# A change to a kernel

A Trainium2 kernel in raw Bass. Each change is traced through the code before it is run; then its result is given, and at the end why.

## The inputs

From the reference program:

~~~python
kernel_name = 'mk_prb_d2_jaxref_r8_7497d0'
~~~

The reference program's inputs, by name, type and shape:

~~~text
L0_attn_x: float32 [1, 2048, 128]
L0_attn_wq: float32 [1024, 128]
L0_attn_w_kv_down: float32 [64, 128]
L0_attn_w_k_up: float32 [1024, 64]
L0_attn_w_v_up: float32 [1024, 64]
L0_attn_wo: float32 [128, 1024]
L0_ffn_weight: float32 [128, 128]
L0_ffn_ln_gamma: float32 [128]
L0_ffn_ln_beta: float32 [128]
L1_attn_q_weight: float32 [128, 16, 8]
L1_attn_v_weight: float32 [128, 16, 8]
L1_attn_out_w: float32 [128, 128]
L1_attn_out_b: float32 [128]
L1_ffn_cn_w1: float32 [128, 128]
L1_ffn_cn_b1: float32 [128]
L1_ffn_cn_w2: float32 [128, 64]
L1_ffn_cn_b2: float32 [64]
L1_ffn_cn_w3: float32 [64, 32]
L1_ffn_cn_b3: float32 [32]
L1_ffn_cn_w4: float32 [32, 1]
L1_ffn_cn_b4: float32 [1]
L1_ffn_gc_w1: float32 [128, 64]
L1_ffn_gc_b1: float32 [64]
L1_ffn_gc_w2: float32 [64, 32]
L1_ffn_gc_b2: float32 [32]
L1_ffn_gc_w3: float32 [32, 1]
L1_ffn_gc_b3: float32 [1]
L1_ffn_adaptive_range: float32 [1]
~~~

## The kernel

This version passes the check below. Parts that the changes do not touch are left out, as marked.

~~~python
from contextlib import ExitStack
import concourse.bass as bass
from concourse import mybir
F32 = mybir.dt.float32
BF16 = mybir.dt.bfloat16
F16 = mybir.dt.float16
I32 = mybir.dt.int32
ALU = mybir.AluOpType
ACT = mybir.ActivationFunctionType
AX = mybir.AxisListType
P = 128
S = 2048
D = 128
H = 16
HD = 64
L = 64
PAIRS = H // 2
CH = 512
NCH = S // CH
NT = S // P
UNITS = sum((4 * c + 4) // 2 for c in range(NCH))
LAG = 2
HIGH_LAG = 4
PBUF = 4
MSHIFT = 2048.0
NEG = -1.0e30
LN_EPS, FFN_EPS, EPS, QB = 1e-5, 1e-3, 1e-5, 128.0
UNIT = [(c, k) for c in range(NCH) for k in range(0, 4 * c + 4, 2)]
CHUNK_END = {u: c for u, (c, k) in enumerate(UNIT) if k == 4 * c + 2}
PIECES = [(t, k, min(CH, (t + 1) * P - k)) for t in range(NT) for k in range(0, (t + 1) * P, CH)]
MAXES = len(PIECES)
PER_SLOT = 2
AHEAD = 12
ROPES = 4 * NCH
ROPE_FIRST = 2
SLOTS = 2 * UNITS
CHUNK_MAXED = {max(p for p, (t, _, _) in enumerate(PIECES) if t // 4 == c): c for c in range(NCH)}
def works_of_slot(w, more):
    def pieces(w):
        e, p = divmod((w + AHEAD) * PER_SLOT, MAXES)
        return [(e, p + j) for j in range(PER_SLOT)] if e < 2 or more else []
    first, second, last = [], [], []
    for e, p in pieces(w - 1):
        if p in CHUNK_MAXED:
            first.append(("mrow", CHUNK_MAXED[p], e))
    for (e, p), place in zip(pieces(w), (first, second)):
        place.append(("max", p, e))
    if more and 0 <= w - ROPE_FIRST < ROPES:
        second.append(("rope", w - ROPE_FIRST, 2))
    for lag, kind in ((1, "sum"), (2, "out")):
        e, u = divmod(w - lag, UNITS)
        if e >= 0 and u in CHUNK_END:
            last.append((kind, CHUNK_END[u], e))
    if w == SLOTS - 1:
        last += [("sum", NCH - 1, 1), ("out", NCH - 1, 1)]
    return first, second, last
def plan(first, more):
    n, slots = first, []
    for w in range(SLOTS):
        places = []
        for place in works_of_slot(w, more):
            places.append([(*use, n + j) for j, use in enumerate(place)])
            n += len(place)
        slots.append(places)
    return slots, n
PROLOGUE = [("rope", r) for r in range(ROPES)]
for _p in range(AHEAD * PER_SLOT):
    PROLOGUE += [("max", _p)] + ([("mrow", CHUNK_MAXED[_p])] if _p in CHUNK_MAXED else [])
PROLOGUE.pop()
BODY, _end = plan(len(PROLOGUE), True)
PER_PAIR = _end - len(PROLOGUE)
assert PER_PAIR % 2 == 0
LAST, _ = plan(len(PROLOGUE), False)
def build(nc, x, wqT, wqpT, wkT, wkpT, wv, woT, mats, cols, rows, cosT, sinT, out):
    with ExitStack() as ctx:
        def sb(name, shape, dt=F32):
            return ctx.enter_context(nc.sbuf_tensor(name, shape, dt))
        def ps(name, shape):
            return ctx.enter_context(nc.psum_tensor(name, shape, F32))
        def sem(name):
            return ctx.enter_context(nc.semaphore(name))
        ST = ps("ST", [P, 2, 2, CH])
        WK = ps("WK", [P, 2, CH])
        OU = ps("OU", [P, CH])
        RS = ps("RS", [P, CH])
        X = sb("X", [P, NT, D])
        XN = sb("XN", [P, NT, D])
        ACC = sb("ACC", [P, NT, D])
        XNT = sb("XNT", [P, S])
        XH = sb("XH", [P, S], F16)
        XL = sb("XL", [P, S], F16)
        LT = sb("LT", [P, S], F16)
        LS = sb("LS", [P, NT, 2, L], F16)
        COS = sb("COS", [P, S])
        SIN = sb("SIN", [P, S])
        WQH = sb("WQH", [P, 2, H * HD], F16)
        WQL = sb("WQL", [P, 2, H * HD], F16)
        WKH = sb("WKH", [P, 2, H * HD], F16)
        WKL = sb("WKL", [P, 2, H * HD], F16)
        GG = sb("GG", [P, H * D])
        MA = sb("MA", [P, mats.shape[1]])
        CO = sb("CO", [P, cols.shape[1]])
        RW = sb("RW", [1, rows.shape[1]])
        QS = sb("QS", [P, 2, S], F16)
        QM = sb("QM", [HD + 1, 2, S], F16)
        KK = sb("KK", [P, 2, S], F16)
        KL = sb("KL", [HD + 1, 2, S], F16)
        SG = sb("SG", [P, 4, S], F16)
        RA = sb("RA", [P, 2, CH])
        RB = sb("RB", [P, 2, CH])
        PR = sb("PR", [P, PBUF, 2, CH])
        PL = sb("PL", [P, PBUF, 2, CH], F16)
        OS = sb("OS", [P, 2, CH])
        RSS = sb("RSS", [P, 2, CH])
        RL = sb("RL", [P, 2, 4])
        MP = sb("MP", [P, NT, 4])
        NM = sb("NM", [P, NT])
        MM = sb("MM", [P, 2, 4], F16)
        MT = sb("MT", [4, 2, P], F16)
        ST6 = sb("ST6", [P, NT, 6])
        MV = sb("MV", [P, NT, 2])
        SD = sb("SD", [P, NT])
        RD = sb("RD", [P, NT])
        AM = sb("AM", [P, 4])
        AMG = sb("AMG", [P, 4])
        EX = sb("EX", [P, 4])
        IV = sb("IV", [P, 4])
        SC = sb("SC", [P, 8])
        TC = sb("TC", [P, 16])
        ONE = sb("ONE", [P, 32], BF16)
        IDB = sb("IDB", [P, P], BF16)
        IDH = sb("IDH", [P, P], F16)
        MK = sb("MK", [P, 2, P], BF16)
        SEL = sb("SEL", [P, 1])
        EPSC = sb("EPSC", [P, 2])
        WT = sb("WT", [P, 2 * D])
        RAW = PR[:, :, :, :].rearrange("p b j n -> p (b j n)")
        WQ = RAW[:, 0:2 * H * HD].rearrange("p (a n) -> p a n", a=2)
        WKU = RAW[:, 2 * H * HD:4 * H * HD].rearrange("p (a n) -> p a n", a=2)
        WV = QS[0:HD, :, :].bitcast(F32).rearrange("p s n -> p (s n)").rearrange("p (h a l) -> p h a l", h=H, a=2)
        WO = KK[0:HD, :, :].bitcast(F32).rearrange("p s n -> p (s n)").rearrange("p (h m) -> p h m", h=H)
        Z = SG[:, 0:2, :].bitcast(F32).rearrange("p a n -> p (a n)").rearrange("p (t d) -> p t d", d=D)
        ZT = XNT
        PH = PR[:, :, :, :].bitcast(BF16).rearrange("p b j (n two) -> p b j n two", two=2)[:, :, :, :, 1]
        def mat(n, rows_=P, cols_=D):
            return MA[0:rows_, n * D:n * D + cols_]
# ... lines 147 to 154 left out
        xn_ready, xnt_ready = sem("xn_ready"), sem("xnt_ready")
        xt_copied = sem("xt_copied")
        split_ready, am_ready, amg_ready = sem("split_ready"), sem("am_ready"), sem("amg_ready")
        wd_ready = sem("wd_ready")
        latt_ready, latt_used = sem("latt_ready"), sem("latt_used")
        lats_ready, lats_used = sem("lats_ready"), sem("lats_used")
        gg_ready, gg_used = sem("gg_ready"), sem("gg_used")
        const_ready = sem("const_ready")
        z_ready, zt_ready, zt_copied = sem("z_ready"), sem("zt_ready"), sem("zt_copied")
        zmax_ready, zmaxg_ready, wf_ready = sem("zmax_ready"), sem("zmaxg_ready"), sem("wf_ready")
        ffn_ready = sem("ffn_ready")
        rope_ready, max_ready, mrow_ready = sem("rope_ready"), sem("max_ready"), sem("mrow_ready")
        sum_ready, out_ready = sem("sum_ready"), sem("out_ready")
        rope_copied, rope_product, rope_summed = sem("rope_copied"), sem("rope_product"), sem("rope_summed")
        high_ready, low_ready = sem("high_ready"), sem("low_ready")
        stacked = [sem("slot0_stacked"), sem("slot1_stacked")]
        piece_done, mneg_ready, mparts_ready = sem("piece_done"), sem("mneg_ready"), sem("mparts_ready")
        mt_copied, mrow_stacked = sem("mt_copied"), [sem("mrow_stacked0"), sem("mrow_stacked1")]
        scores_ready, probs_ready, low_probs = sem("scores_ready"), sem("probs_ready"), sem("low_probs")
        unit_summed, chunk_copied = sem("unit_summed"), sem("chunk_copied")
        rl_ready, acc_ready = sem("rl_ready"), sem("acc_ready")
        x1_stats, x1_std, x1n, x1t, x1t_copied = (sem("x1_stats"), sem("x1_std"), sem("x1n"), sem("x1t"),
                                                  sem("x1t_copied"))
        m1_ready, m1_copied = sem("m1_ready"), sem("m1_copied")
        gc_mm, gc_act, gc_done = sem("gc_mm"), sem("gc_act"), sem("gc_done")
        cn_mm, cn_act, cn_tw, cn_out = sem("cn_mm"), sem("cn_act"), sem("cn_twist"), sem("cn_out")
        y_ready, y_done, stored = sem("y_ready"), sem("y_done"), sem("stored")
        block = ctx.enter_context(nc.Block())
        def bank_of(n):
            return n % 2
        def bank_read(kind, a, e, i):
            if kind == "rope":
                return rope_copied, i * ROPES + a + 1
            if kind == "max":
                return piece_done, i * (2 * MAXES) + e * MAXES + a + 1
            chunks = i * (2 * NCH) + e * NCH + a
            if kind == "mrow":
                return mt_copied, chunks + 1
            return (rl_ready, chunks + 1) if kind == "sum" else (acc_ready, chunks + NCH + 1)
        @block.sync
        def _(sp):
            sp.dma_start(X[:, :, :], x.rearrange("(t p) d -> p t d", p=P)).then_inc(x_in, 16)
            sp.dma_start(MA[:, :], mats).then_inc(m_in, 16)
            sp.dma_start(CO[:, :], cols).then_inc(m_in, 16)
            sp.dma_start(RW[:, :], rows).then_inc(m_in, 16)
            sp.dma_start(WQ[:, 0, :], wqT).then_inc(w_in, 16)
            sp.dma_start(WQ[:, 1, :], wqpT).then_inc(w_in, 16)
            for half in range(2):
                sp.dma_start(WKU[half * L:half * L + L, 0, :], wkT).then_inc(w_in, 16)
                sp.dma_start(WKU[half * L:half * L + L, 1, :], wkpT).then_inc(w_in, 16)
            sp.dma_start(COS[:, :], cosT).then_inc(t_in, 16)
            sp.dma_start(SIN[:, :], sinT).then_inc(t_in, 16)
            for half in range(2):
                sp.dma_start(WV[:, :, half, :], wv.rearrange("(h d) l -> d h l", d=HD)).then_inc(g_in, 16)
            sp.dma_start(WO[:, :, :], woT.rearrange("(h d) m -> d h m", d=HD)).then_inc(g_in, 16)
            def stack(slot):
                q0 = slot * HD
                for dst, part in ((QS[0:HD, slot, :], 0), (QS[HD:P, slot, :], 1), (QM[0:HD, slot, :], 0),
                                  (KK[0:HD, slot, :], 2), (KK[HD:P, slot, :], 2), (KL[0:HD, slot, :], 3)):
                    sp.dma_start(dst, SG[q0:q0 + HD, part, :]).then_inc(stacked[slot], 16)
            def mrow(i, e, c):
                sp.wait_ge(mt_copied, i * (2 * NCH) + e * NCH + c + 1)
                sp.dma_start(QM[HD:HD + 1, e % 2, c * CH:(c + 1) * CH], MT[:, c % 2, :]).then_inc(mrow_stacked[c % 2], 16)
            sp.wait_ge(low_ready, 2 * NCH)
            sp.wait_ge(high_ready, 2 * NCH)
            stack(0)
            stack(1)
            mrow(0, 0, 0)
            mrow(0, 0, 1)
            def pair(i, more):
                for e, c in ((0, 2), (0, 3), (1, 0), (1, 1)):
                    mrow(i, e, c)
                if more:
                    sp.wait_ge(low_ready, i * (2 * NCH) + 4 * NCH)
                    sp.wait_ge(high_ready, i * (2 * NCH) + 4 * NCH)
                    sp.wait_ge(scores_ready, i * SLOTS + UNITS)
                    stack(0)
                for e, c in ((1, 2), (1, 3)) + (((2, 0), (2, 1)) if more else ()):
                    mrow(i, e, c)
                if more:
                    sp.wait_ge(scores_ready, i * SLOTS + SLOTS)
                    stack(1)
            with sp.Fori(0, PAIRS - 1) as i:
                pair(i, True)
            pair(PAIRS - 1, False)
            for c in range(NCH):
                sp.wait_ge(y_done, c + 1)
                sp.dma_start(out.rearrange("(t p) d -> p t d", p=P)[:, 4 * c:4 * c + 4, :],
                             X[:, 4 * c:4 * c + 4, :]).then_inc(stored, 16)
            sp.wait_ge(stored, 16 * NCH)
        @block.tensor
        def _(pe):
            def tile_T(src_tile, c, copied, n):
                bank = ST[:, c // 2, c % 2, :]
                for t in range(4):
                    mm = pe.transpose(bank[:, t * P:(t + 1) * P], src_tile(4 * c + t), mat(IDENT))
                mm.then_inc(n, 1)
            pe.wait_ge(m_in, 48)
            for c in range(NCH):
                pe.wait_ge(xn_ready, 4 * c + 4)
                tile_T(lambda t: XN[:, t, :], c, None, xnt_ready)
            pe.wait_ge(wd_ready, 1)
            for c in range(NCH):
                pe.wait_ge(xt_copied, c + 1)
                pe.wait_ge(split_ready, c + 1)
                pe.matmul(ST[:, c // 2, c % 2, :], WT[:, 0:P], XNT[:, c * CH:(c + 1) * CH],
                          start=True, stop=True).then_inc(latt_ready, 1)
            for g in range(2):
                for t in range(8):
                    mm = pe.matmul(WK[:, g, t * L:(t + 1) * L], XNT[:, (8 * g + t) * P:(8 * g + t + 1) * P],
                                   WT[:, 0:L], start=True, stop=True, skip_group_check=True)
                mm.then_inc(lats_ready, 1)
            pe.wait_ge(g_in, 48)
            for h in range(H):
                bank = (OU, RS)[h // 4 % 2]
                if h % 4 == 0 and h >= 8:
                    pe.wait_ge(gg_used, h // 4 - 1)
                mm = pe.matmul(bank[:, h % 4 * D:(h % 4 + 1) * D],
                               WV[:, h, :, :].rearrange("d a l -> d (a l)"), WO[:, h, :],
                               start=True, stop=True, skip_group_check=True)
                if h % 4 == 3:
                    mm.then_inc(gg_ready, 1)
            for c in range(NCH):
                pe.wait_ge(latt_used, c + 1)
                pe.wait_ge(z_ready, 4 * c + 4)
                tile_T(lambda t: Z[:, t, :], c, None, zt_ready)
            pe.wait_ge(wf_ready, 1)
            for c in range(NCH):
                pe.wait_ge(zt_copied, c + 1)
                for t in range(4):
                    mm = pe.matmul(ST[:, c // 2, c % 2, t * P:(t + 1) * P],
                                   ZT[:, (4 * c + t) * P:(4 * c + t + 1) * P], WT[:, P:2 * P],
                                   start=True, stop=True, skip_group_check=True)
                mm.then_inc(ffn_ready, 1)
            pe.wait_ge(acc_ready, NCH)
            pe.wait_ge(lats_used, 2)
            pe.wait_ge(gg_used, 4)
            pe.wait_ge(const_ready, 1)
            pe.sem_inc(unit_summed, PBUF)
            def rope(r, n, pair_):
                kind, c, swapped = r // (2 * NCH), r // 2 % NCH, r % 2
                bank = WK[:, bank_of(n), :]
                cs = slice(c * CH, (c + 1) * CH)
                def w(t):
                    return t[:, swapped, 0:P] if isinstance(pair_, int) and pair_ == 0 else t[:, swapped, bass.ds(pair_ * P, P)]
                if kind == 0:
                    pe.matmul(bank, w(WQH), XH[:, cs], start=True, stop=False)
                    pe.matmul(bank, w(WQH), XL[:, cs], start=False, stop=False)
                    mm = pe.matmul(bank, w(WQL), XH[:, cs], start=False, stop=True)
                else:
                    pe.matmul(bank, w(WKH), LT[:, cs], start=True, stop=False)
                    mm = pe.matmul(bank, w(WKL), LT[:, cs], start=False, stop=True)
                mm.then_inc(rope_ready, 1)
            def max_piece(p, n, slot):
                t, k, w = PIECES[p]
                bank = WK[:, bank_of(n), 0:w]
                diagonal = k + w == (t + 1) * P
                mm = pe.matmul(bank, QS[:, slot, t * P:(t + 1) * P], KK[:, slot, k:k + w],
                               start=True, stop=not diagonal)
                if diagonal:
                    mm = pe.matmul(WK[:, bank_of(n), w - P:w], IDB[:, :], MK[:, 0, :], start=False, stop=True)
                mm.then_inc(max_ready, 1)
            def mrow(c, n, chunks):
                pe.wait_ge(mparts_ready, chunks + 1)
                pe.transpose(WK[:, bank_of(n), :].bitcast(F16)[0:4, 0:P], MM[:, c % 2, :], IDH[:, :])\
                    .then_inc(mrow_ready, 1)
            def scores(g, j):
                slot, (c, k0) = g // UNITS % 2, UNIT[g % UNITS]
                for k in (k0 + j,):
                    n0 = max(0, k - 4 * c) * P
                    bank = ST[:, g % 2, j, n0:CH]
                    q = slice(c * CH + n0, (c + 1) * CH)
                    diagonal = k >= 4 * c
                    pe.matmul(bank, KK[:, slot, k * P:(k + 1) * P], QS[:, slot, q], start=True, stop=False)
                    mm = pe.matmul(bank, KL[:, slot, k * P:(k + 1) * P], QM[:, slot, q],
                                   start=False, stop=not diagonal)
                    if diagonal:
                        mm = pe.matmul(ST[:, g % 2, j, n0:n0 + P], IDB[:, :], MK[:, 1, :],
                                       start=False, stop=True)
                if j == 1:
                    mm.then_inc(scores_ready, 1)
            def values(g):
                c, k0 = UNIT[g % UNITS]
                b = g % PBUF
                n0 = [max(0, k0 + j - 4 * c) * P for j in range(2)]
                for j in range(2):
                    pe.matmul(OU[:, n0[j]:CH], LS[:, k0 + j, :, :].rearrange("p a l -> p (a l)"),
                              PH[:, b, j, n0[j]:CH], start=(k0 + j == 0), stop=False, skip_group_check=True)
                for j in range(2):
                    pe.matmul(OU[HD * j:HD * j + HD, n0[j]:CH], LS[:, k0 + j, 0, :], PL[:, b, j, n0[j]:CH],
                              start=False, stop=(k0 == 4 * c + 2), skip_group_check=True)
                for j in range(2):
                    row = 0 if c == 0 else 64 * j
                    for part, src in enumerate((PH, PL)):
                        mm = pe.matmul(RS[row + 32 * part:row + 32 * part + 32, n0[j]:CH], ONE[:, :],
                                       src[:, b, j, n0[j]:CH], start=(k0 == 0 and (j == 0 or c > 0)),
                                       stop=(k0 == 4 * c + 2), skip_group_check=True)
                mm.then_inc(unit_summed, 1)
            def sums(e, c, n):
                rows_ = HD if c == 0 else P
                for t in range(4):
                    mm = pe.matmul(WK[:, bank_of(n), t:t + 1], RSS[0:rows_, c % 2, t * P:(t + 1) * P],
                                   SEL[0:rows_, :], start=True, stop=True, skip_group_check=True)
                mm.then_inc(sum_ready, 1)
            def outs(e, c, n, i):
                g = (GG[:, bass.ds(i * (2 * D) + e * D, D)] if not isinstance(i, int)
                     else GG[:, (2 * i + e) * D:(2 * i + e + 1) * D])
                for t in range(4):
                    mm = pe.matmul(WK[:, bank_of(n), t * P:(t + 1) * P], OS[:, c % 2, t * P:(t + 1) * P], g,
                                   start=True, stop=True, skip_group_check=True)
                mm.then_inc(out_ready, 1)
            def pair(i, slots, more):
                units = i * SLOTS
                used = []
                def work(kind, a, e, n):
                    if len(used) < 2:
                        pe.wait_ge(acc_ready, i * (2 * NCH) + NCH)
                        pe.wait_ge(piece_done, i * (2 * MAXES) + AHEAD * PER_SLOT)
                    else:
                        pe.wait_ge(*bank_read(*used[-2], i))
                    used.append((kind, a, e))
                    if kind == "rope":
                        rope(a, n, i + 1)
                    elif kind == "mrow":
                        mrow(a, n, i * (2 * NCH) + e * NCH + a)
                    elif kind == "max":
                        if a == 0:
                            pe.wait_ge(stacked[e % 2], i * 96 + 96 * (e // 2 + 1))
                        max_piece(a, n, e % 2)
                    else:
                        pe.wait_ge(chunk_copied, i * (2 * NCH) + e * NCH + a + 1)
                        if kind == "sum":
                            sums(e, a, n)
                        else:
                            outs(e, a, n, i)
                for w, (first, second, last) in enumerate(slots):
                    e = w // UNITS
                    g = w + LAG
                    made = g < SLOTS or more
                    for use in first:
                        work(*use)
                    if made:
                        c, k0 = UNIT[g % UNITS]
                        if k0 == 0:
                            pe.wait_ge(mrow_stacked[c % 2], i * 64 + 32 * (g // UNITS) + 16 * (c // 2) + 16)
                        pe.wait_ge(probs_ready, units + g - 1)
                        scores(g, 0)
                    for use in second:
                        work(*use)
                    if made:
                        scores(g, 1)
                    c, k0 = UNIT[w % UNITS]
                    if w == 0:
                        pe.wait_ge(acc_ready, i * (2 * NCH) + NCH)
                    elif k0 == 0:
                        pe.wait_ge(chunk_copied, i * (2 * NCH) + e * NCH + c)
                    pe.wait_ge(low_probs, units + w + 1)
                    values(w)
                    for use in last:
                        work(*use)
            for n, (kind, a) in enumerate(PROLOGUE):
                if n >= 2:
                    was, b = PROLOGUE[n - 2]
                    pe.wait_ge({"rope": rope_product, "max": piece_done, "mrow": mt_copied}[was], b + 1)
                if kind == "rope":
                    rope(a, n, 0)
                elif kind == "max":
                    if a == 0:
                        pe.wait_ge(stacked[0], 96)
                    max_piece(a, n, 0)
                else:
                    mrow(a, n, a)
            pe.wait_ge(mrow_stacked[0], 16)
            for g in range(LAG):
                scores(g, 0)
                scores(g, 1)
            with pe.Fori(0, PAIRS - 1) as i:
                pair(i, BODY, True)
            pair(PAIRS - 1, LAST, False)
            pe.wait_ge(chunk_copied, H * NCH)
            pe.matmul(OU[:, 0:D], mat(V1), mat(Q1), start=True, stop=True).then_inc(m1_ready, 1)
            pe.wait_ge(m1_copied, 1)
            pe.matmul(OU[:, 0:D], WT[:, 0:D], mat(WO1T), start=True, stop=True).then_inc(m1_ready, 1)
            pe.wait_ge(m1_copied, 2)
            pe.matmul(OU[:, 0:D], mat(Q1T), WT[:, D:2 * D], start=True, stop=True).then_inc(m1_ready, 1)
            pe.wait_ge(probs_ready, H * UNITS)
            for c in range(NCH):
                pe.wait_ge(x1n, 4 * c + 4)
                tile_T(lambda t: XN[:, t, :], c, None, x1t)
            pe.wait_ge(gc_done, 1)
            pe.matmul(RS[0:64, 0:1], mat(GW1, P, 64), TC[:, 4:5], start=True, stop=True).then_inc(gc_mm, 1)
            pe.wait_ge(gc_act, 1)
            pe.matmul(RS[0:32, 0:1], mat(GW2, 64, 32), TC[0:64, 5:6], start=True, stop=True).then_inc(gc_mm, 1)
            pe.wait_ge(gc_act, 2)
            pe.matmul(RS[:, 0:1], mat(GW3, 32, P), TC[0:32, 6:7], start=True, stop=True).then_inc(gc_mm, 1)
            pe.wait_ge(gc_act, 3)
            for cyc in range(3):
                for c in range(NCH):
                    n = cyc * NCH + c
                    cs = slice(c * CH, (c + 1) * CH)
                    bank, twist = ST[:, c // 2, c % 2, :], WK[:, c % 2, :]
                    if cyc == 0:
                        pe.wait_ge(x1t_copied, 4)
                    else:
                        pe.wait_ge(cn_out, n - NCH + 1)
                    if cyc == 0 and c == 0:
                        pe.wait_ge(acc_ready, H * NCH + 4)
                    if n >= 2:
                        pe.wait_ge(cn_out, n - 1)
                    src = XNT if cyc == 0 else COS
                    pe.matmul(twist, mat(PERM), src[:, cs], start=True, stop=True)
                    pe.matmul(bank, mat(CW1), src[:, cs], start=True, stop=True).then_inc(cn_mm, 1)
                    pe.wait_ge(cn_act, 4 * n + 1)
                    pe.matmul(bank[0:64, :], mat(CW2, P, 64), RA[:, 0, :], start=True, stop=True)\
                        .then_inc(cn_mm, 1)
                    pe.wait_ge(cn_act, 4 * n + 2)
                    pe.matmul(bank[0:32, :], mat(CW3, 64, 32), RA[0:64, 1, :], start=True, stop=True)\
                        .then_inc(cn_mm, 1)
                    pe.wait_ge(cn_act, 4 * n + 3)
                    pe.matmul(bank, mat(CW4, 32, P), RB[0:32, 0, :], start=True, stop=True).then_inc(cn_mm, 1)
            pe.wait_ge(m1_copied, 3)
            for c in range(NCH):
                pe.wait_ge(cn_out, 2 * NCH + NCH)
                bank = ST[:, c // 2, c % 2, :]
                for t in range(4):
                    ts = slice((4 * c + t) * P, (4 * c + t + 1) * P)
                    o = bank[:, t * P:(t + 1) * P]
                    pe.matmul(o, XNT[:, ts], GG[:, 0:D], start=True, stop=False, skip_group_check=True)
                    pe.matmul(o, COS[:, ts], mat(IDENT), start=False, stop=False, skip_group_check=True)
                    mm = pe.matmul(o, RW[:, D:2 * D], RW[:, 0:D], start=False, stop=True, skip_group_check=True)
                mm.then_inc(y_ready, 1)
        @block.vector
        def _(v):
            chain = [0]
            def link(ins):
                chain[0] += 1
                ins.then_inc(dve, 1)
                v.wait_ge(dve, chain[0])
            def stats(src, eps_col, ready, std):
                for t in range(NT):
                    last = v.bn_stats(ST6[:, t, :], src[:, t, :])
                link(last)
                for t in range(NT):
                    last = v.bn_aggr(MV[:, t, :], ST6[:, t, :])
                last.then_inc(ready, 1)
                v.wait_ge(std, 1)
                link(v.reciprocal(RD[:, :], SD[:, :]))
# ... lines 502 to 594 left out
                v.wait_ge(ffn_ready, c + 1)
                v.scalar_tensor_tensor(out=ACC[:, 4 * c:4 * c + 4, :].rearrange("p t d -> p (t d)"),
                                       in0=ST[:, c // 2, c % 2, :], scalar=SC[:, 5:6],
                                       in1=X[:, 4 * c:4 * c + 4, :].rearrange("p t d -> p (t d)"),
                                       op0=ALU.mult, op1=ALU.add).then_inc(acc_ready, 1)
            v.wait_ge(t_in, 32)
            def max_of(p, n, h):
                t, k, w = PIECES[p]
                v.wait_ge(max_ready, h * MAXES + p + 1)
                v.tensor_reduce(MP[:, t, k // CH:k // CH + 1], WK[:, bank_of(n), 0:w], AX.X, ALU.max)\
                    .then_inc(piece_done, 1)
            def mneg(c, i, e):
                chunks = i * (2 * NCH) + e * NCH + c
                v.wait_ge(piece_done, (i * (2 * MAXES) + e * MAXES) + max(p for p, d in CHUNK_MAXED.items() if d == c) + 1)
                best = MP[:, 4 * c:4 * c + 4, 0]
                if c:
                    v.tensor_reduce(NM[:, 4 * c:4 * c + 4], MP[:, 4 * c:4 * c + 4, 0:c + 1], AX.X, ALU.max)\
                        .then_inc(mneg_ready, 1)
                    best = NM[:, 4 * c:4 * c + 4]
                    v.wait_ge(mneg_ready, i * (2 * NCH - 2) + e * (NCH - 1) + c)
                if not (isinstance(i, int) and i == 0 and e == 0 and c < 2):
                    v.wait_ge(mrow_ready, chunks - 1)
                v.tensor_scalar(MM[:, c % 2, :], best, -1.0 / MSHIFT, None, ALU.mult).then_inc(mparts_ready, 1)
            def mrow_copy(c, n, chunks):
                v.wait_ge(mrow_ready, chunks + 1)
                v.tensor_copy(MT[:, c % 2, :], WK[:, bank_of(n), :].bitcast(F16)[0:4, 0:P]).then_inc(mt_copied, 1)
            def low_of(g, units):
                c, k0 = UNIT[g % UNITS]
                b = g % PBUF
                v.wait_ge(probs_ready, units + g + 1)
                if k0 < 4 * c:
                    last = v.tensor_tensor(PL[:, b, :, :], PR[:, b, :, :], PH[:, b, :, :], ALU.subtract)
                else:
                    for j in range(2):
                        n0 = (k0 + j - 4 * c) * P
                        last = v.tensor_tensor(PL[:, b, j, n0:CH], PR[:, b, j, n0:CH], PH[:, b, j, n0:CH],
                                               ALU.subtract)
                last.then_inc(low_probs, 1)
            def recip(c, n, chunks):
                v.wait_ge(sum_ready, chunks + 1)
                v.reciprocal(RL[:, c % 2, :], WK[:, bank_of(n), 0:4]).then_inc(rl_ready, 1)
            def add_out(c, n, chunks):
                v.wait_ge(out_ready, chunks + 1)
                v.wait_ge(rl_ready, chunks + 1)
                v.wait_ge(acc_ready, chunks + NCH)
                for t in range(4):
                    a = ACC[:, 4 * c + t, :]
                    last = v.scalar_tensor_tensor(out=a, in0=WK[:, bank_of(n), t * P:(t + 1) * P],
                                                  scalar=RL[:, c % 2, t:t + 1], in1=a,
                                                  op0=ALU.mult, op1=ALU.add)
                last.then_inc(acc_ready, 1)
            def works(uses, i):
                for kind, a, e, n in uses:
                    h = i * 2 + e
                    chunks = i * (2 * NCH) + e * NCH + a
                    if kind == "max":
                        t, k, _ = PIECES[a]
                        if k == 0 and t % 4 == 0:
                            v.wait_ge(mparts_ready, i * (2 * NCH) + e * NCH + t // 4)
                        max_of(a, n, h)
                        if a in CHUNK_MAXED:
                            mneg(CHUNK_MAXED[a], i, e)
                    elif kind == "mrow":
                        v.wait_ge(mrow_stacked[a % 2], i * 64 + 32 * e + 16 * (a // 2))
                        mrow_copy(a, n, chunks)
                    elif kind == "sum":
                        recip(a, n, chunks)
                    elif kind == "out":
                        add_out(a, n, chunks)
            def pair(i, slots):
                for w, (first, second, last) in enumerate(slots):
                    low_of(w, i * SLOTS)
                    works(first, i)
                    works(second, i)
                    works(last, i)
            for n, (kind, a) in enumerate(PROLOGUE):
                if kind == "rope":
                    r, c, swapped = a, a // 2 % NCH, a % 2
                    v.wait_ge(rope_ready, r + 1)
                    if r >= 2 and swapped == 0:
                        v.wait_ge(low_ready, r // 2)
                    v.tensor_tensor(RB[:, swapped, :], WK[:, bank_of(n), :],
                                    (COS, SIN)[swapped][:, c * CH:(c + 1) * CH], ALU.mult)\
                        .then_inc(rope_product, 1)
                elif kind == "max":
                    max_of(a, n, 0)
                    if a in CHUNK_MAXED:
                        mneg(CHUNK_MAXED[a], 0, 0)
                else:
                    mrow_copy(a, n, a)
            with v.Fori(0, PAIRS - 1) as i:
                pair(i, BODY)
            pair(PAIRS - 1, LAST)
            v.wait_ge(acc_ready, H * NCH + 4)
            for t in range(NT):
                last = v.bn_stats(ST6[:, t, :], ACC[:, t, :])
            link(last)
            for t in range(NT):
                last = v.bn_aggr(MV[:, t, :], ST6[:, t, :])
            last.then_inc(x1_stats, 1)
            v.wait_ge(x1_std, 1)
            link(v.reciprocal(RD[:, :], SD[:, :]))
            for t in range(NT):
                v.tensor_scalar(XN[:, t, :], ACC[:, t, :], MV[:, t, 0:1], RD[:, t:t + 1],
                                ALU.subtract, ALU.mult).then_inc(x1n, 1)
            v.wait_ge(m1_ready, 1)
            v.tensor_tensor(WT[:, 0:D], OU[:, 0:D], mat(BLK), ALU.mult).then_inc(m1_copied, 1)
            v.wait_ge(m1_ready, 2)
            v.tensor_copy(WT[:, D:2 * D], OU[:, 0:D]).then_inc(m1_copied, 1)
            v.wait_ge(m1_ready, 3)
            v.tensor_copy(GG[:, 0:D], OU[:, 0:D]).then_inc(m1_copied, 1)
            link(v.tensor_scalar(TC[:, 10:11], CO[:, C_B4:C_B4 + 1], 0.5, None, ALU.mult))
            link(v.tensor_scalar(TC[:, 11:12], CO[:, G_B3:G_B3 + 1], 0.5, None, ALU.mult))
            v.wait_ge(x1t_copied, 4)
            link(v.tensor_reduce(TC[:, 7:8], XNT[:, :], AX.X, ALU.add))
            v.tensor_scalar(TC[:, 4:5], TC[:, 7:8], 1.0 / S, None, ALU.mult).then_inc(gc_done, 1)
            v.wait_ge(gc_act, 3)
            link(v.tensor_scalar(TC[:, 8:9], TC[:, 7:8], 0.7, None, ALU.mult))
            link(v.tensor_scalar(TC[:, 0:1], TC[:, 8:9], CO[:, AR:AR + 1], 0.1, ALU.mult, ALU.add))
            link(v.tensor_scalar(TC[:, 1:2], CO[:, AR:AR + 1], 0.3, None, ALU.mult))
            for n in range(3 * NCH):
                c = n % NCH
                cs = slice(c * CH, (c + 1) * CH)
                src = XNT if n < NCH else COS
                v.wait_ge(cn_act, 4 * n + 4)
                link(v.tensor_scalar(RB[:, 1, :], RB[:, 1, :], TC[:, 1:2], TC[:, 0:1], ALU.mult, ALU.add))
                link(v.tensor_tensor(RB[:, 1, :], RB[:, 1, :], WK[:, c % 2, :], ALU.mult))
                v.tensor_tensor(COS[:, cs], src[:, cs], RB[:, 1, :], ALU.add).then_inc(cn_out, 1)
            for c in range(NCH):
                v.wait_ge(y_ready, c + 1)
                v.tensor_tensor(X[:, 4 * c:4 * c + 4, :].rearrange("p t d -> p (t d)"),
                                ACC[:, 4 * c:4 * c + 4, :].rearrange("p t d -> p (t d)"),
                                ST[:, c // 2, c % 2, :], ALU.add).then_inc(y_done, 1)
        @block.scalar
        def _(act):
            act.wait_ge(var_ready, 1)
            act.activation(SD[:, :], MV[:, :, 1], ACT.Sqrt, bias=EPSC[:, 0:1]).then_inc(std_ready, 1)
            for c in range(NCH):
                act.wait_ge(xnt_ready, c + 1)
                act.activation(XNT[:, c * CH:(c + 1) * CH], ST[:, c // 2, c % 2, :], ACT.Copy)\
                    .then_inc(xt_copied, 1)
            act.wait_ge(var_ready, 2)
            act.activation(SD[:, :], MV[:, :, 1], ACT.Sqrt, bias=EPSC[:, 1:2]).then_inc(std_ready, 1)
            for c in range(NCH):
                act.wait_ge(zt_ready, c + 1)
                act.wait_ge(lats_ready, 2)
                act.wait_ge(split_ready, NCH)
                act.activation(ZT[:, c * CH:(c + 1) * CH], ST[:, c // 2, c % 2, :], ACT.Copy)\
                    .then_inc(zt_copied, 1)
            def high(k, n):
                kind, c = divmod(k, NCH)
                act.wait_ge(rope_summed, n + 1)
                act.activation(SG[:, 2 * kind, c * CH:(c + 1) * CH], RB[:, 0, :], ACT.Copy).then_inc(high_ready, 1)
            def probs(g, units):
                c, k0 = UNIT[g % UNITS]
                act.wait_ge(scores_ready, units + g + 1)
                act.wait_ge(unit_summed, units + g + 1)
                if k0 < 4 * c:
                    last = act.activation(PR[:, g % PBUF, :, :], ST[:, g % 2, :, :], ACT.Exp, scale=SC[:, 0:1])
                else:
                    for j in range(2):
                        n0 = (k0 + j - 4 * c) * P
                        last = act.activation(PR[:, g % PBUF, j, n0:CH], ST[:, g % 2, j, n0:CH], ACT.Exp,
                                              scale=SC[:, 0:1])
                last.then_inc(probs_ready, 1)
            def copy_chunk(e, c, w, i):
                act.wait_ge(unit_summed, i * SLOTS + PBUF + w + 1)
                if e == 0 and c < 2:
                    act.wait_ge(acc_ready, i * (2 * NCH) + NCH)
                else:
                    act.wait_ge(out_ready, i * (2 * NCH) + e * NCH + c - 1)
                rows_ = HD if c == 0 else P
                act.activation(RSS[0:rows_, c % 2, :], RS[0:rows_, :], ACT.Copy)
                act.activation(OS[:, c % 2, :], OU[:, :], ACT.Copy).then_inc(chunk_copied, 1)
            def rope_copy(r, n, i):
                act.wait_ge(rope_ready, i * ROPES + ROPES + r + 1)
                act.wait_ge(rope_product, i * ROPES + ROPES + r - 1)
                act.activation(RA[:, r % 2, :], WK[:, bank_of(n), :], ACT.Copy).then_inc(rope_copied, 1)
            def pair(i, slots, more):
                for w, (first, second, last) in enumerate(slots):
                    k, odd = divmod(w - ROPE_FIRST - HIGH_LAG, 2)
                    if more and not odd and 0 <= k < 2 * NCH:
                        if k == 0:
                            act.wait_ge(stacked[0], i * 96 + 96)
                            act.wait_ge(stacked[1], i * 96 + 96)
                        high(k, i * (2 * NCH) + 2 * NCH + k)
                    for kind, a, e, n in second:
                        if kind == "rope":
                            rope_copy(a, n, i)
                    if w + LAG < SLOTS or more:
                        probs(w + LAG, i * SLOTS)
                    e, u = divmod(w, UNITS)
                    if u in CHUNK_END:
                        copy_chunk(e, CHUNK_END[u], w, i)
            for k in range(2 * NCH):
                high(k, k)
            for g in range(LAG):
                probs(g, 0)
            with act.Fori(0, PAIRS - 1) as i:
                pair(i, BODY, True)
            pair(PAIRS - 1, LAST, False)
            act.wait_ge(x1_stats, 1)
            act.activation(SD[:, :], MV[:, :, 1], ACT.Sqrt, bias=EPSC[:, 0:1]).then_inc(x1_std, 1)
# ... lines 798 to 823 left out
        def _(pool):
# ... lines 825 to 830 left out
            def rotated(k):
                kind, c = divmod(k, NCH)
                return 2 * kind, slice(c * CH, (c + 1) * CH)
            def add(k, n):
                pool.wait_ge(rope_product, n * 2 + 2)
                pool.tensor_tensor(RB[:, 0, :], RB[:, 0, :], RB[:, 1, :], ALU.add).then_inc(rope_summed, 1)
            def low(k, n):
                part, cs = rotated(k)
                pool.wait_ge(high_ready, n + 1)
                pool.tensor_tensor(SG[:, part + 1, cs], RB[:, 0, :], SG[:, part, cs], ALU.subtract)\
                    .then_inc(low_ready, 1)
            for k in range(2 * NCH):
                add(k, k)
                low(k, k)
            with pool.Fori(0, PAIRS - 1) as i:
                for k in range(2 * NCH):
                    part, cs = rotated(k)
# ... lines 848 to 855 left out
def causal(transposed):
    import numpy as np
    m = np.triu(np.full((P, P), NEG, np.float32), 1)
    return m.T if transposed else m
def rotary():
    import numpy as np
    inv = (1.0 / np.float32(10000.0) ** (np.arange(0, HD, 2, dtype=np.float32) / np.float32(HD))).astype(np.float32)
    ang = (np.arange(S, dtype=np.float32)[None, :] * inv[:, None]).astype(np.float64)
    cos, sin = np.cos(ang).astype(np.float32), np.sin(ang).astype(np.float32)
    return np.concatenate([cos] * 4), np.concatenate([-sin, sin] * 2)
def twist():
    import numpy as np
    m = np.zeros((D, D), np.float32)
    for target, (source, sign) in enumerate(((2, 1), (3, -1), (0, -1), (1, 1))):
        for j in range(32):
            m[source * 32 + j, target * 32 + j] = sign
    return m
def kernel(**inputs):
# ... lines 874 to 878 left out
    def swapped(w):
        return w.reshape(H, 2, HD // 2, -1)[:, ::-1].reshape(H * HD, -1)
    def wide(a):
        a = a if a.ndim == 2 else a[None, :]
        full = np.zeros((P, D), np.float32)
        full[:a.shape[0], :a.shape[1]] = a
        return full
    def every(v, n=P):
        return np.broadcast_to(v.reshape(1, -1), (n, v.size))
# ... lines 888 to 891 left out
    mats = [np.eye(P, dtype=np.float32), np.concatenate([wd, wd], 1), g["L0_ffn_weight"],
            every(g["L0_ffn_ln_gamma"]), every(g["L0_ffn_ln_beta"]), causal(False), causal(True),
            q1, q1.T, v1, g["L1_attn_out_w"].T, blocks, twist(),
            g[c + "w1"], g[c + "w2"], g[c + "w3"], np.broadcast_to(g[c + "w4"], (32, P)),
# ... lines 896 to 904 left out
    arrays = dict(
# ... lines 906 to 908 left out
        cosT=cos, sinT=sin)
    nc = bacc.Bacc("TRN2", target_bir_lowering=False, num_devices=1)
    arrays = {k: np.ascontiguousarray(a) for k, a in arrays.items()}
    args = {k: nc.dram_tensor(k, a.shape, mb.dt.from_np(a.dtype), kind="ExternalInput").ap()
            for k, a in arrays.items()}
    args["out"] = nc.dram_tensor("out", (S, D), F32, kind="ExternalOutput").ap()
# ... lines 915 to 918 left out
~~~

## The check

Each version is built for the chip and then run in the instruction-level simulator with its race detector on. The run must end, and the outputs must be finite and agree with the reference within bounds. A version can fail by a data race, a semaphore race, a deadlock, NaN or inf, wrong values, a read of memory that it has not written, or a refusal by the build. The simulator fills memory that was never written with NaN and refuses most reads of bytes that still belong to an earlier tile.

## Change 1, to the kernel above

~~~diff
--- before.py
+++ after.py
@@ -19,7 +19,7 @@
 NCH = S // CH
 NT = S // P
 UNITS = sum((4 * c + 4) // 2 for c in range(NCH))
-LAG = 2
+LAG = 3
 HIGH_LAG = 4
 PBUF = 4
 MSHIFT = 2048.0
@@ -30,7 +30,7 @@
 PIECES = [(t, k, min(CH, (t + 1) * P - k)) for t in range(NT) for k in range(0, (t + 1) * P, CH)]
 MAXES = len(PIECES)
 PER_SLOT = 2
-AHEAD = 12
+AHEAD = 13
 ROPES = 4 * NCH
 ROPE_FIRST = 2
 SLOTS = 2 * UNITS
@@ -66,7 +66,6 @@
 PROLOGUE = [("rope", r) for r in range(ROPES)]
 for _p in range(AHEAD * PER_SLOT):
     PROLOGUE += [("max", _p)] + ([("mrow", CHUNK_MAXED[_p])] if _p in CHUNK_MAXED else [])
-PROLOGUE.pop()
 BODY, _end = plan(len(PROLOGUE), True)
 PER_PAIR = _end - len(PROLOGUE)
 assert PER_PAIR % 2 == 0
@@ -221,8 +220,9 @@
             stack(1)
             mrow(0, 0, 0)
             mrow(0, 0, 1)
+            mrow(0, 0, 2)
             def pair(i, more):
-                for e, c in ((0, 2), (0, 3), (1, 0), (1, 1)):
+                for e, c in ((0, 3), (1, 0), (1, 1)):
                     mrow(i, e, c)
                 if more:
                     sp.wait_ge(low_ready, i * (2 * NCH) + 4 * NCH)
@@ -234,6 +234,7 @@
                 if more:
                     sp.wait_ge(scores_ready, i * SLOTS + SLOTS)
                     stack(1)
+                    mrow(i, 2, 2)
             with sp.Fori(0, PAIRS - 1) as i:
                 pair(i, True)
             pair(PAIRS - 1, False)
@@ -661,11 +662,12 @@
                         recip(a, n, chunks)
                     elif kind == "out":
                         add_out(a, n, chunks)
-            def pair(i, slots):
+            def pair(i, slots, more):
                 for w, (first, second, last) in enumerate(slots):
-                    low_of(w, i * SLOTS)
                     works(first, i)
                     works(second, i)
+                    if w + 1 < SLOTS or more:
+                        low_of(w + 1, i * SLOTS)
                     works(last, i)
             for n, (kind, a) in enumerate(PROLOGUE):
                 if kind == "rope":
@@ -682,9 +684,10 @@
                         mneg(CHUNK_MAXED[a], 0, 0)
                 else:
                     mrow_copy(a, n, a)
+            low_of(0, 0)
             with v.Fori(0, PAIRS - 1) as i:
-                pair(i, BODY)
-            pair(PAIRS - 1, LAST)
+                pair(i, BODY, True)
+            pair(PAIRS - 1, LAST, False)
             v.wait_ge(acc_ready, H * NCH + 4)
             for t in range(NT):
                 last = v.bn_stats(ST6[:, t, :], ACC[:, t, :])
~~~

### Trace

1. The diff, hunk by hunk.
 - `LAG = 3`: PE writes `scores` and ACT runs `probs` one unit further ahead, touching `ST` (two slots by `g % 2`), `QM`, `PR`, `scores_ready` and `probs_ready`.
 - `AHEAD = 13`: 26 max pieces in the prologue instead of 24, touching `WK` banks, `MP`, `piece_done` and the slot plan.
 - `PROLOGUE.pop()` removed: the last prologue entry stays.
 - Sync: `mrow(0, 0, 2)` moves into its prologue, `(0, 2)` leaves the first loop of `pair`, and `mrow(i, 2, 2)` is added after `stack(1)`. These touch `MT`, `QM` row 64, `mt_copied` and `mrow_stacked[0]`.
 - DVE: `low_of(w + 1)` runs after `second`, `low_of(0, 0)` runs before the loop, and `more` is passed. These touch `PL`, `PR` and `low_probs`.

2. Plan counts. `UNITS` is 2+4+6+8 = 20, `SLOTS` is 40 and `MAXES` is 4+8+12+16 = 40. `CHUNK_MAXED` is {3:0, 11:1, 23:2, 39:3}. The prologue now has 16 ropes, pieces 0 to 25 and mrows 0, 1, 2, so 45 entries ending in max 24 and max 25. Slot 0 takes pieces 26 and 27, and `pieces(-1)` gives 24 and 25, so no mrow 2 is repeated. Per pair, the body still moves each work by a whole period, and `bank_of` is consistent if `PER_PAIR` is even: 80 maxes, 8 mrows, 16 ropes, 8 sums and 8 outs make 120. The first two works of a pair wait `piece_done` at 80i + 26, which covers max 24 and 25 on both `WK` banks. The plan is sound.

3. Does `probs` with a lag of 3 still respect the four `PR` slots? `act.wait_ge(unit_summed, units + g + 1)`, with PE's initial increment of 4, needs g - 3 completed `values`, so unit g - 4 has left slot g % 4. At slot w ACT waits for `values(w - 1)`, which PE issues without needing `probs(w + 3)`. `PL` is covered because `low_of(g)` follows `probs_ready` for g. That holds for every g.

4. DVE order against PE. PE at slot w runs `first`, half of `scores(w + 3)` behind `probs(w + 1)`, `second`, the other half, then `values(w)` behind `low_probs` w + 1. DVE issues `low_of(w)` at the end of slot w - 1's `second`, before `last`. `low_of(w + 1)` needs `probs(w + 1)`, whose scores PE issued at slot w - 2 and whose buffer needs `values(w - 3)`. No cycle appears. At the pair edge, `low_of(40, 40i)` uses `UNIT[0]` and waits 40i + 41, and the next pair starts at `low_of(1)`. The last pair skips it by `w + 1 < SLOTS or more`.

5. Steady scores on `ST`. `pe.wait_ge(probs_ready, units + g - 1)` requires units up to g - 2 to be read, the previous occupant of `ST[:, g % 2]`. For w = 0, g = 3 it waits for 2, meaning units 0 and 1. Inside the loop this is right.

6. Are the prologue's scores covered in the same way? The lines are
 `for g in range(LAG):` / `scores(g, 0)` / `scores(g, 1)`
 and `scores` contains no wait. With LAG 2 only slots 0 and 1 were filled. Now g = 2 runs and `ST[:, 2 % 2, j, n0:CH]` is `ST[:, 0]`, the banks holding unit 0. ACT reads them in `probs(0, 0)` after `scores_ready` reaches 1. PE goes from `scores(1, 1)` straight to `scores(2, 0)` with `start=True`. The only wait before the loop is `pe.wait_ge(mrow_stacked[0], 16)`, and `probs_ready` is first waited on at w = 0. Nothing orders PE's write after ACT's Exp read. The Trainium skill's PSUM page says a TensorE write and a ScalarE read of one bank and quadrant at once is a collision that hardware does not arbitrate. This is an unordered pair on every schedule.

7. What does unit 2 read? `UNIT[2]` is (1, 0), so `QM[:, slot, q]` covers columns 512 to 1023, including row 64, written by `mrow(0, 0, 1)` with `.then_inc(mrow_stacked[1], 16)`. The prologue waits only on `mrow_stacked[0]`. In the loop `if k0 == 0` waits on the right semaphore, but the first such g there is unit 6. Thus the row-64 read of chunk 1 is also unordered with the DMA that writes it. The DMA is issued after piece 11, with fourteen more pieces following, so the bytes have probably landed; the order is still missing.

8. The extra mrow. DVE's prologue branch runs `mrow_copy(a, n, a)` without a `mrow_stacked` wait, whereas `works` has `v.wait_ge(mrow_stacked[a % 2], i * 64 + 32 * e + 16 * (a // 2))`. Formerly mrow 2 sat in slot 0's `first` and waited for 16. Now it is in the prologue and writes `MT[:, 0, :]`, which the DMA of `mrow(0, 0, 0)` reads. `mrow_copy` waits only `mrow_ready` at 3; PE's transpose of mrow 2 waits `mparts_ready` at 3 and the mt_copied or piece waits of the `WK` bank. None of these follows that DMA's completion. This is a second unordered pair, earlier in time than step 6: DVE write against DMA read of `MT`.

9. A side effect on `mrow_stacked[0]`. `mrow(0, 0, 2)` increments the same semaphore as `mrow(0, 0, 0)`, and it can be issued without the first one having completed, since step 8's wait is gone. PE's wait for 16 could then be met by parts of both. The Trainium skill's DMA page warns that two DMAs in flight on one semaphore make an intermediate count meaningless. That is a semaphore race, but the DVE write to `MT` in step 8 comes before the second DMA can start, because that DMA waits `mt_copied` at 3.

10. Moved sync rows in the loop. mrow of (2, 2) is planned from global piece 103, taken at slot 38, so the mrow falls in slot 39's `first`. Sync reaches `mrow(i, 2, 2)` after scores_ready at 40i + 40, which PE reaches at slot 37. Scores of chunk 2 of the next pair, unit 6, come at slot 3 of that pair. (0, 3) is made at slot 7 and needed at slot 9 by unit 12. (1, 2) follows `stack(0)`, which waits for low of the last rope pair, high being at slot 20; unit 26 needs it at slot 23. No wait closes a cycle there.

11. Weighing. No deadlock was found in the counts. Three orderings are missing, all in the prologue: `MT[:, 0]` overwritten by DVE against the DMA read, `ST[:, 0]` overwritten by `scores(2)` against `probs(0)`, and `QM` row 64 of chunk 1. Each is an unordered access on every schedule, and the `ST` one is likely to overlap in time as well, with wrong probabilities behind it. The semaphore race on `mrow_stacked[0]` follows from the first of these and ranks after it. The forecast is a data race.

Verdict before the run: it fails with a data race (chance of passing: 3 in 100).

### Result

The version failed with a data race.

~~~text
RaceCondition: Single-core race (core 0)
WRITE(MT) without proper synchronization with prior op READ(MT) that updates mrow_stacked0 to 16, but this WRITE only waited on mrow_stacked0 >= 0. The prior op is SDMA packets on HWDGE queue of SP (qSPDynamicHW) engines 0,1,2,3 (#27 on engine 0).
Prior Instruction I-82 :  SP DMACopy wait:S[mt_copied]>=1 out=[dt.float16@QM_set+262144:[[4096, 1], [128, 4], [1, 128]]] in=[dt.float16@MT_set:[[256, 4], [1, 1], [1, 128]]] queue=qSPDynamicHW mode=Copy oob_is_err=True cce_op=AluOpType.bypass single_packet=False ant_dge_precooked=False  update:S[mrow_stacked0]+=16
Current Instruction I-3208 : DVE TensorCopy wait:S[mrow_ready]>=3 out=[dt.float16@MT_set:[[256, 4], [1, 128]]] in=[dt.float16@WK_set:[[2048, 4], [1, 128]]]  update:S[mt_copied]++1
~~~

## Trying a fix

Step 8 found it: I-3208, the DVE copy after mrow_ready>=3, overwrites MT while I-82, the DMA after mt_copied>=1, may still read it; mrow_stacked0 is waited on only at 0, not 16. The repair must supply that wait, plus the PE prologue waits missing in steps 6 and 7.

~~~diff
--- before.py
+++ after.py
@@ -426,6 +426,10 @@
                 else:
                     mrow(a, n, a)
-            pe.wait_ge(mrow_stacked[0], 16)
             for g in range(LAG):
+                c, k0 = UNIT[g]
+                if k0 == 0:
+                    pe.wait_ge(mrow_stacked[c % 2], 16 * (c // 2) + 16)
+                if g >= 2:
+                    pe.wait_ge(probs_ready, g - 1)
                 scores(g, 0)
                 scores(g, 1)
@@ -684,4 +688,6 @@
                         mneg(CHUNK_MAXED[a], 0, 0)
                 else:
+                    if a >= 2:
+                        v.wait_ge(mrow_stacked[a % 2], 16 * (a // 2))
                     mrow_copy(a, n, a)
             low_of(0, 0)
~~~

The DVE wait at 16 orders the third row's copy after the first DMA and, through `mt_copied`, orders the second increment of `mrow_stacked[0]` after the first. PE takes unit 2 only after `probs_ready` 1 and `mrow_stacked[1]` 16. ACT reaches unit 0 without unit 2's scores, and SP issues both rows without them, so no cycle appears. The remaining risk is a hidden race in the loop or in the left-out Pool lines. Chance of passing: 87 in 100.

The patched version passed the check.

The run confirms the patch as a whole. It does not test the two hunks apart, and the patched version was not run on a chip. The patch cures the fault: DVE's wait is the one that `works` uses, and PE's waits match those of the loop. It gives up the overlap of the third row's copy with the first row's DMA, and of unit 2's scores with unit 0's Exp read and with the second row's DMA. `LAG = 3` and `AHEAD = 13` stay.

## Why change 1 failed

The deciding rule is the check's, and the DMA page of the Trainium skill agrees: another engine may overwrite the source of an SP DMA only behind a wait from which that DMA's completion follows, as from a wait for the full increment of its semaphore. `MT` has two slots, so its third row must wait for the first row's DMA. Before the change that row fell in slot 0's `first`, where `works` waited `i * 64 + 32 * e + 16 * (a // 2)`. A chip has nothing else that keeps DVE from overwriting the slot during the read, so harm is possible there; the many max pieces in between make it unlikely for this pair (not run).

The trace in hindsight. Step 8 decided it, naming both accesses and the lost wait; it calls the pair a second one, but after steps 6 and 7 it is the third. Step 10 is false in "which PE reaches at slot 37": `scores_ready` at 40i + 40 comes with g = 39, and w + 3 = 39 gives slot 36. Its conclusion survives, since unit 6 of the next pair is made at that pair's slot 3.

The `ST` and `QM` pairs of steps 6 and 7 are real by the code but not shown by a run, since the failing run reported `MT` first. The patched version has neither. The race on the shared count in step 9 is also gone there, because DVE's new wait precedes `mt_copied` 3.

The left-out lines carried no step except step 10's search for a cycle, which leans on Pool's loop body (not printed in full).

To carry over. When a larger lead moves work from a loop body into a prologue, compare the prologue's own branch with the body's wait by wait, above all where a two-slot buffer gets its third use: here the third mrow and the third scores unit.
